# A change to a kernel

A Trainium2 kernel in raw Bass. Each change is traced through the code before it is run; then its result is given, and at the end why.

## The inputs

The reference program's inputs, by name, type and shape:

~~~text
x: float32 [8, 256, 1024]
itok_B_0_23: int32 [8]
itok_B_0_7: int32 [8]
L0_cond_W: float32 [1024, 1024]
L0_cond_b: float32 [1024]
L0_cond_lora_As: float32 [32, 1024, 16]
L0_cond_lora_Bs: float32 [32, 16, 1024]
L1_cond_W: float32 [1024, 1024]
L1_cond_Wr: float32 [8, 1024]
L1_cond_A: float32 [8, 16, 1024]
L1_cond_B: float32 [8, 1024, 16]
~~~

## The kernel

This version passes the check below. Parts that the changes do not touch are left out, as marked.

~~~python
from contextlib import ExitStack
import concourse.bass as bass
from concourse import mybir
F32 = mybir.dt.float32
F32R = mybir.dt.float32r
I32 = mybir.dt.int32
U32 = mybir.dt.uint32
ALU = mybir.AluOpType
ACT = mybir.ActivationFunctionType
P = 128
BANK = 512
LANG_BIAS = 5.0
SCALING = 32.0 / 16.0
def build(nc, x, adapter_ids, language_ids, w0, bias0, lora_a0, lora_b0, w1, w_router, lora_a1, lora_b1, out):
    BATCH, SEQ, D = x.shape
    SLOTS, _, R0 = lora_a0.shape
    E, R1, _ = lora_a1.shape
    O = w0.shape[0]
    TILES = BATCH * SEQ // P
    KT = D // P
    OT = O // P
    PER_BANK = BANK // P
    ER = E * R1
    AR = ER + E
    PIECES = 3
    PIECE = (O + 2 * R0) // PIECES
# ... lines 27 to 32 left out
    x1_scratch = nc.dram_tensor("x1_scratch", (P, D), F32, kind="Internal").ap()
    ctx = ExitStack()
    with ctx:
        def sb(name, shape, dt=F32):
            return ctx.enter_context(nc.sbuf_tensor(name, shape, dt))
        def pb(name, shape):
            return ctx.enter_context(nc.psum_tensor(name, shape, F32))
        def sem(name):
            return ctx.enter_context(nc.semaphore(name))
# ... lines 42 to 46 left out
        b0_raw = sb("b0_raw", [P, O])
# ... lines 48 to 50 left out
        x1_turned_rows, x1_turned_blocks = sb("x1_turned_rows", [P, D]), sb("x1_turned_blocks", [P, D])
        x1T_hi, x1T_lo = sb("x1T_hi", [P, KT, P], F32R), sb("x1T_lo", [P, KT, P], F32R)
        outs = sb("outs", [P, 2, O])
        stage = sb("stage", [P, 2, D])
# ... lines 55 to 84 left out
        g_bank = pb("g_bank", [P, BANK])
        ids_in = sem("ids_in")
        languages_in = sem("languages_in")
        bias_in = sem("bias_in")
        x_in = sem("x_in")
        x1_stored, x1_in = sem("x1_stored"), sem("x1_in")
        a0_in, b0_in = sem("a0_in"), sem("b0_in")
        raw_in = [sem(f"raw_in{s}") for s in range(3)]
        out_stored = [sem("out_stored_even"), sem("out_stored_odd")]
        ident_made, consts_made, b0_cleared = sem("ident_made"), sem("consts_made"), sem("b0_cleared")
        pool_step, b1_ordered = sem("pool_step"), sem("b1_ordered")
        one_added, w_lo_by_pool = sem("one_added"), sem("w_lo_by_pool")
        a0_split, b0_split, bias_split = sem("a0_split"), sem("b0_split"), sem("bias_split")
        b1_turned = sem("b1_turned")
        x0_used, x1_used = sem("x0_used"), sem("x1_used")
        h_summed, h_turned, y0_summed = sem("h_summed"), sem("h_turned"), sem("y0_summed")
        ar_summed, g_turned, y1_summed = sem("ar_summed"), sem("g_turned"), sem("y1_summed")
        w_hi_done, b1_hi_done = sem("w_hi_done"), sem("b1_hi_done")
        x_hi_done, x1_hi_done = sem("x_hi_done"), sem("x1_hi_done")
        h_part_done, hT_done, bias_hi_done = sem("h_part_done"), sem("hT_done"), sem("bias_hi_done")
        exp_done, g_hi_done, out_done = sem("exp_done"), sem("g_hi_done"), sem("out_done")
        w_turned, x_turned, x1_turned = sem("w_turned"), sem("x_turned"), sem("x1_turned")
        w_lo_by_dve, b1_lo_done = sem("w_lo_by_dve"), sem("b1_lo_done")
        x_lo_done, x1_lo_done = sem("x_lo_done"), sem("x1_lo_done")
        h_stacked, gap_done, gated_done, g_lo_done = sem("h_stacked"), sem("gap_done"), sem("gated_done"), sem("g_lo_done")
        setup_step, h_step, gate_step = sem("setup_step"), sem("h_step"), sem("gate_step")
        loads = ([("w0", t) for t in list(range(OT - 3, OT)) + list(range(OT - 3))] + [("a1", 0)] + [("w1", t) for t in range(OT - 2, OT)]
                 + [("router", 0)] + [("w1", t) for t in range(OT - 2)])
        B1_LOAD = len(loads)
        EARLY = OT + 1
        raw_slots = [stage[:, 0, :], outs[:, 0, :], x1_turned_rows[:, :]]
        turned_slots = [stage[:, 1, :], outs[:, 1, :], x1_turned_blocks[:, :]]
        def slot_of(u):
            return u % 3 if u < EARLY else (u - EARLY) % 2
        def last_user(u):
            before = [v for v in range(u) if slot_of(v) == slot_of(u)]
            return before[-1] if before else None
        def arrivals(u):
            return sum(16 if v == B1_LOAD else 64 for v in range(u + 1) if slot_of(v) == slot_of(u))
        def gets_one(u):
            return loads[u][0] in ("w0", "w1")
        def additions(u):
            return len([v for v in range(u + 1) if gets_one(v)])
        def loaded_through(names):
            return 1 + max(u for u, load in enumerate(loads) if load in names)
        pool_lows = ()
        def wait_split(engine, count):
            by_pool = len([u for u in range(count) if u in pool_lows])
            if count > by_pool:
                engine.wait_ge(w_lo_by_dve, count - by_pool)
            if by_pool:
                engine.wait_ge(w_lo_by_pool, by_pool)
        H0_AT, H1_AT, X1L_AT = OT - 3, OT + 2, OT + 3
        LATE = (3, OT - 2, OT, OT + 4)
        assert H0_AT < OT <= H1_AT < X1L_AT < B1_LOAD
        b1_staged, b1_rows = raw_slots[slot_of(B1_LOAD)], turned_slots[slot_of(B1_LOAD)]
        def in_place(blocks, ks=slice(0, KT)):
            return blocks.rearrange("p (b k j) -> p b k j", b=4, k=KT)[:, :, ks, :]
        def chunks(target, ks=slice(0, KT)):
            return target[:, ks, :].rearrange("p k (b j) -> p b k j", b=4)
        def weight_target(u, w):
            kind, t = loads[u]
            turned = turned_slots[slot_of(u)]
            if kind == "router":
                return w[1][:, :, O + ER:O + AR], turned[:, 0:KT * 32].rearrange("p (k j) -> p k j", k=KT)[:, :, 0:E]
            start = {"w0": t * P, "w1": t * P, "a1": O}[kind]
            return chunks(w[kind != "w0"][:, :, start:start + P]), in_place(turned)
        def b1_target(b1, g):
            return b1[:, :].rearrange("q (p j) -> q j p", j=OT)[:, g * PER_BANK:(g + 1) * PER_BANK, :]
        def b1_bank(g):
            return (h_bank, g_bank)[g][:, :].rearrange("p (k n) -> p k n", k=PER_BANK)
        block = ctx.enter_context(nc.Block())
        @block.sync
        def _(sp):
            def load_blocks(dst, src, arrived):
                for a in range(4):
                    sp.dma_start(dst[32 * a:32 * a + 32, :].rearrange("j (b n) -> j b n", b=4),
                                 src[:, D // 4 * a:D // 4 * (a + 1)].rearrange("(b j) n -> j b n", b=4)
                                 ).then_inc(arrived, 16)
            def load_weights(u):
                if last_user(u) is not None:
                    sp.wait_ge(w_turned, last_user(u) + 1)
                slot = raw_slots[slot_of(u)]
                arrived = raw_in[slot_of(u)]
                if u == B1_LOAD:
                    sp.dma_start(slot.rearrange("p (e n) -> p e n", e=E),
                                 lora_b1.rearrange("e (p j) r -> p e (j r)", p=P)).then_inc(arrived, 16)
                    return
                kind, t = loads[u]
                if kind == "router":
                    for a in range(4):
                        sp.dma_start(slot[32 * a:32 * a + E, 0:D // 4], w_router[:, D // 4 * a:D // 4 * (a + 1)]
                                     ).then_inc(arrived, 16)
                else:
                    rows = {"w0": w0, "w1": w1, "a1": a1_rows}[kind]
                    load_blocks(slot, rows[t * P:(t + 1) * P, :], arrived)
            def load_x(i):
                load_blocks(x_blocks[:, :], x_rows[bass.ds(i * P, P), :], x_in)
            def store_x1(i):
                sp.wait_ge(x1_turned, 2 * i + 2)
                sp.dma_start(x1_scratch, x1_turned_rows[:, :]).then_inc(x1_stored, 16)
            def place_x1(i):
                sp.wait_ge(x1_stored, 16 * (i + 1))
                load_blocks(x1_turned_blocks[:, :], x1_scratch, x1_in)
            def slot_id(b):
                return sp.value_load(adapters[0:1, bass.ds(b, 1)], min_val=0, max_val=SLOTS - 1)
            def load_a0(s):
                for a in range(4):
                    sp.dma_start(a0_raw[32 * a:32 * a + 32, :, :],
                                 lora_a0[bass.ds(s, 1), D // 4 * a:D // 4 * (a + 1), :].rearrange(
                                     "s (k c) r -> c (s k) r", k=KT)).then_inc(a0_in, 16)
            def load_b0(s):
                for q in range(4):
                    sp.dma_start(b0_raw[q * R0:(q + 1) * R0, :],
                                 lora_b0[bass.ds(s, 1), :, :].rearrange("s r o -> (s r) o")).then_inc(b0_in, 16)
            def store_out(i, slot):
                sp.wait_ge(out_done, 2 * (i + 1))
                sp.dma_start(out_rows[bass.ds(i * P, P), :], outs[:, slot, :]).then_inc(out_stored[slot], 16)
            sp.dma_start(adapters[0:1, :], adapter_ids.rearrange("(a b) -> a b", a=1)).then_inc(ids_in, 16)
            load_x(0)
            for u in range(3):
                load_weights(u)
            sp.wait_ge(ids_in, 16)
            first_id = slot_id(0)
            load_a0(first_id)
            for u in range(3, OT - 2):
                load_weights(u)
            load_b0(first_id)
            sp.wait_ge(b0_cleared, 1)
            for row in (64, 96):
                sp.dma_start(b0_raw[row:row + 1, :], bias0.rearrange("(a b) -> a b", a=1)).then_inc(bias_in, 16)
            for u in range(OT - 2, OT):
                load_weights(u)
            sp.dma_start(languages[:, :], language_ids.rearrange("(a b) -> a b", a=1).to_broadcast([P, BATCH])
                         ).then_inc(languages_in, 16)
            sp.wait_ge(x_turned, 1)
            load_x(1)
            for u in range(OT, OT + 3):
                load_weights(u)
            store_x1(0)
            load_weights(OT + 3)
            wait_split(sp, EARLY)
            place_x1(0)
            for u in range(OT + 4, B1_LOAD + 1):
                load_weights(u)
            for slot in range(2):
                sp.sem_inc(out_stored[slot], 16)
            with sp.Fori(1, TILES // 2) as n:
                s = slot_id(n)
                sp.wait_ge(a0_split, n)
                load_a0(s)
                sp.wait_ge(b0_split, n)
                load_b0(s)
                for slot in range(2):
                    i = 2 * n + slot
                    sp.wait_ge(x_turned, i)
                    load_x(i)
                    store_x1(i - 1)
# ... lines 243 to 248 left out
            for slot in range(2):
                sp.wait_ge(out_stored[slot], 16 * (TILES // 2 + 1))
        @block.gpsimd
        def _(pool):
            steps = [0]
            def link(ins):
                steps[0] += 1
                ins.then_inc(pool_step, 1)
                pool.wait_ge(pool_step, steps[0])
            link(nc.gpsimd.memset(ident[:, :], 0.0))
            nc.gpsimd.affine_select(out=ident[:, :], in_=ident[:, :], compare_op=ALU.not_equal, fill=1.0, base=0,
                                    pattern=[[-1, P]], channel_multiplier=1).then_inc(ident_made, 1)
            pool.wait_ge(ident_made, 1)
            nc.gpsimd.memset(b0_raw[:, :], 0.0).then_inc(b0_cleared, 1)
            pool.wait_ge(b0_cleared, 1)
            link(nc.gpsimd.memset(one[:, :], 1.0))
            link(nc.gpsimd.memset(h_stack[:, :, :], 0.0))
            link(nc.gpsimd.memset(h_stack[:, 2:4, 0:1], 1.0))
            nc.gpsimd.iota(experts[:, :], pattern=[[1, E]], base=0, channel_multiplier=0,
                           allow_small_or_imprecise_dtypes=True).then_inc(consts_made, 1)
            pool.wait_ge(consts_made, 1)
            def split_a0(b, done):
                pool.wait_ge(a0_in, 64 * (b + 1))
                nc.gpsimd.tensor_tensor(out=a0[:, :, 0:R0], in0=a0_raw[:, :, :],
                                        in1=one[:, :].rearrange("p (a b) -> p a b", a=1).to_broadcast([P, KT, R0]),
                                        op=ALU.mult).then_inc(pool_step, 1)
                pool.wait_ge(pool_step, done)
                nc.gpsimd.tensor_tensor(out=a0[:, :, R0:2 * R0], in0=a0_raw[:, :, :],
                                        in1=a0[:, :, 0:R0].bitcast(F32), op=ALU.subtract).then_inc(a0_split, 1)
                pool.wait_ge(a0_split, b + 1)
            def high_b0(b, done):
                pool.wait_ge(b0_in, 64 * (b + 1))
                nc.gpsimd.tensor_tensor(out=b0[0:64, :], in0=b0_raw[0:64, :], in1=one[0:64, :].to_broadcast([64, O]),
                                        op=ALU.mult).then_inc(pool_step, 1)
                pool.wait_ge(pool_step, done)
            def low_b0(b):
                nc.gpsimd.tensor_tensor(out=b0[32:64, :], in0=b0_raw[32:64, :],
                                        in1=b0[32:64, :].bitcast(F32), op=ALU.subtract).then_inc(b0_split, 1)
                pool.wait_ge(b0_split, b + 1)
            def x_low(i):
                for bank in range(2):
                    ks = slice(bank * PER_BANK, (bank + 1) * PER_BANK)
                    pool.wait_ge(x_hi_done, 2 * i + bank + 1)
                    nc.gpsimd.tensor_tensor(out=chunks(xT_lo, ks), in0=in_place(x_turned_blocks[:, :], ks),
                                            in1=chunks(xT_hi, ks).bitcast(F32), op=ALU.subtract).then_inc(x_lo_done, 1)
                    pool.wait_ge(x_lo_done, 2 * i + bank + 1)
            def add_one(u):
                t = loads[u][1]
                pool.wait_ge(raw_in[slot_of(u)], arrivals(u))
                group = slice(32 * (t // 2), 32 * (t // 2) + 32)
                first = raw_slots[slot_of(u)][group, 128 * (t % 2):128 * (t % 2) + 32]
                diagonal = bass.AP(tensor=first.tensor, offset=first.offset,
                                   ap=[list(first.ap[0]), [D // 4 + 32, 4], [1, 32]])
                ones = ident[group, group].rearrange("p (a n) -> p a n", a=1).to_broadcast([32, 4, 32])
                nc.gpsimd.tensor_tensor(out=diagonal, in0=diagonal, in1=ones, op=ALU.add).then_inc(one_added, 1)
                pool.wait_ge(one_added, additions(u))
            def low_weights(u):
                pool.wait_ge(w_hi_done, u + 1)
                lo, src = weight_target(u, (w0_lo, w1_lo))
                hi, _ = weight_target(u, (w0_hi, w1_hi))
                nc.gpsimd.tensor_tensor(out=lo, in0=src, in1=hi.bitcast(F32), op=ALU.subtract).then_inc(w_lo_by_pool, 1)
                pool.wait_ge(w_lo_by_pool, len([v for v in pool_lows if v <= u]))
            for u in range(3):
                add_one(u)
            split_a0(0, steps[0] + 1)
            for u in range(3, OT - 2):
                add_one(u)
            high_b0(0, steps[0] + 2)
            add_one(OT - 2)
            low_b0(0)
            add_one(OT - 1)
            pool.wait_ge(bias_hi_done, 1)
            nc.gpsimd.tensor_tensor(out=b0[96:128, :], in0=b0_raw[96:128, :],
                                    in1=b0[96:128, :].bitcast(F32), op=ALU.subtract).then_inc(bias_split, 1)
            pool.wait_ge(bias_split, 1)
            for u in range(OT, B1_LOAD):
                if gets_one(u):
                    add_one(u)
                if u in pool_lows:
                    low_weights(u)
            pool.wait_ge(raw_in[slot_of(B1_LOAD)], arrivals(B1_LOAD))
            wait_split(pool, last_user(B1_LOAD) + 1)
            nc.gpsimd.tensor_copy(b1_rows.rearrange("p (j e r) -> p e j r", j=OT, e=E),
                                  b1_staged.rearrange("p (e j r) -> p e j r", e=E, j=OT)).then_inc(b1_ordered, 1)
            pool.wait_ge(b1_ordered, 1)
            base = steps[0] + 2
            with pool.Fori(1, TILES // 2) as n:
                pool.wait_ge(h_summed, 2 * n)
                split_a0(n, 2 * n + (base - 1))
                x_low(2 * n)
                pool.wait_ge(y0_summed, PIECES * 2 * n)
                high_b0(n, 2 * n + base)
                low_b0(n)
                x_low(2 * n + 1)
        @block.tensor
        def _(pe):
            def turn_b1():
                pe.wait_ge(b1_ordered, 1)
                for g in range(2):
                    for k in range(PER_BANK):
                        j = g * PER_BANK + k
                        last = nc.tensor.transpose(b1_bank(g)[:, k, :], b1_rows[:, j * P:(j + 1) * P], ident[:, :])
                    last.then_inc(b1_turned, 1)
            def base0(i, piece):
                start = piece * PIECE
                low_end = min(start + PIECE, O)
                last_piece = piece == PIECES - 1
                bank = acc0[:, piece, :]
                for k in range(KT):
                    nc.tensor.matmul(bank[:, 0:PIECE], xT_hi[:, k, :], w0_hi[:, k, start:start + PIECE],
                                     start=(k == 0), stop=False)
                    nc.tensor.matmul(bank[:, 0:low_end - start], xT_hi[:, k, :], w0_lo[:, k, start:low_end],
                                     start=False, stop=False)
                    last = nc.tensor.matmul(bank[:, 0:PIECE], xT_lo[:, k, :], w0_hi[:, k, start:start + PIECE],
                                            start=False, stop=last_piece and k == KT - 1)
                if last_piece:
                    last.then_inc(h_summed, 1)
                if piece == 1:
                    last.then_inc(x0_used, 1)
            def tile_ready(i, b):
                pe.wait_ge(x_lo_done, 2 * i + 2)
                pe.wait_ge(x1_turned, 2 * i)
                pe.wait_ge(a0_split, b + 1)
            def base1(j, piece):
                last_piece = piece == PIECES - 1
                if last_piece:
                    pe.wait_ge(x1_lo_done, 2 * j + 2)
                    if not (isinstance(j, int) and j == 0):
                        pe.wait_ge(out_done, 2 * j)
                start, end = piece * PIECE1, min((piece + 1) * PIECE1, O + AR)
                for k in range(KT):
                    for x_part, w_part in ((x1T_hi, w1_hi), (x1T_hi, w1_lo), (x1T_lo, w1_hi)):
                        final = k == KT - 1 and x_part is x1T_lo
                        last = nc.tensor.matmul(acc1[:, piece, 0:end - start], x_part[:, k, :],
                                                w_part[:, k, start:end], start=(k == 0 and w_part is w1_hi and x_part is x1T_hi),
                                                stop=last_piece and final)
                if last_piece:
                    last.then_inc(ar_summed, 1)
                if piece == 1:
                    last.then_inc(x1_used, 1)
            def turn_h(i):
                pe.wait_ge(h_stacked, i + 1)
                nc.tensor.transpose(h_bank[:, 0:P], h_stack[:, :, :].rearrange("p a b -> p (a b)"),
                                    ident[:, :]).then_inc(h_turned, 1)
            def lora0(i, b):
                pe.wait_ge(hT_done, i + 1)
                pe.wait_ge(b0_split, b + 1)
                pe.wait_ge(bias_split, 1)
                for piece in (PIECES - 1, 0, 1):
                    start, end = piece * PIECE, min((piece + 1) * PIECE, O)
                    nc.tensor.matmul(acc0[:, piece, 0:end - start], hT[:, :], b0[:, start:end], start=False,
                                     stop=True, skip_group_check=(piece == PIECES - 1)).then_inc(y0_summed, 1)
            def turn_g(j):
                pe.wait_ge(gated_done, j + 1)
                nc.tensor.transpose(g_bank[:, 0:P], gated[:, :], ident[:, :]).then_inc(g_turned, 1)
            def lora1(j):
                pe.wait_ge(g_lo_done, j + 1)
                for piece in (PIECES - 1, 0, 1):
                    start, end = piece * PIECE1, min((piece + 1) * PIECE1, O)
                    for g_part, b_part in ((gT_hi, b1_hi), (gT_hi, b1_lo), (gT_lo, b1_hi)):
                        final = g_part is gT_lo
                        last = nc.tensor.matmul(acc1[:, piece, 0:end - start], g_part[:, :], b_part[:, start:end],
                                                start=False, stop=final, skip_group_check=(piece == PIECES - 1))
                    last.then_inc(y1_summed, 1)
            pe.wait_ge(ident_made, 1)
            pe.wait_ge(x_lo_done, 2)
            pe.wait_ge(a0_split, 1)
            for piece in (2, 0, 1):
                tiles = range(piece * PIECE // P, min((piece + 1) * PIECE - 1, O - 1) // P + 1)
                wait_split(pe, loaded_through([("w0", t) for t in tiles]))
                base0(0, piece)
                if piece == 0:
                    turn_h(0)
            lora0(0, 0)
            tile_ready(1, 0)
            base0(1, 2)
            base0(1, 0)
            turn_h(1)
            base0(1, 1)
            lora0(1, 0)
            turn_b1()
            for piece in (2, 0, 1):
                tiles = range(piece * PIECE1 // P, min((piece + 1) * PIECE1 - 1, O - 1) // P + 1)
                wait_split(pe, loaded_through([("w1", t) for t in tiles] + [("a1", 0), ("router", 0)]))
                base1(0, piece)
            pe.wait_ge(b1_lo_done, 2)
            turn_g(0)
            with pe.Fori(1, TILES // 2) as n:
                for s in range(2):
                    i = 2 * n + s
                    tile_ready(i, n)
                    base0(i, 2)
                    lora1(i - 2)
                    base0(i, 0)
# ... lines 443 to 456 left out
        def _(act):
            def copy(dst, src, scale=1.0):
                return nc.scalar.activation(dst, src, ACT.Copy, scale=scale)
            def high_weights(lo, hi):
                for u in range(lo, hi):
                    act.wait_ge(w_turned, u + 1)
                    dst, src = weight_target(u, (w0_hi, w1_hi))
                    copy(dst, src).then_inc(w_hi_done, 1)
            def b1_highs():
                for g in range(2):
                    act.wait_ge(b1_turned, g + 1)
                    copy(b1_target(b1_hi, g), b1_bank(g)).then_inc(b1_hi_done, 1)
            def x_highs(i):
                act.wait_ge(x_turned, i + 1)
                if not (isinstance(i, int) and i == 0):
                    act.wait_ge(x0_used, i)
                for bank in range(2):
                    ks = slice(bank * PER_BANK, (bank + 1) * PER_BANK)
                    copy(chunks(xT_hi, ks), in_place(x_turned_blocks[:, :], ks)).then_inc(x_hi_done, 1)
            def x1_highs(i):
                act.wait_ge(x1_in, 64 * (i + 1))
                if not (isinstance(i, int) and i == 0):
                    act.wait_ge(x1_used, i)
                for bank in range(2):
                    ks = slice(bank * PER_BANK, (bank + 1) * PER_BANK)
                    copy(chunks(x1T_hi, ks), in_place(x1_turned_blocks[:, :], ks)).then_inc(x1_hi_done, 1)
            def y_out(j, slot, stores_before):
                act.wait_ge(out_stored[slot], 16 * (stores_before + 1))
                cols = slice((PIECES - 1) * PIECE1, O)
                act.wait_ge(y1_summed, 3 * j + 1)
                copy(outs[:, slot, cols], acc1[:, PIECES - 1, 0:O - (PIECES - 1) * PIECE1]).then_inc(out_done, 1)
                cols = slice(0, 2 * PIECE1)
                act.wait_ge(y1_summed, 3 * j + 3)
                copy(outs[:, slot, cols].rearrange("p (c n) -> p c n", c=2), acc1[:, 0:2, 0:PIECE1]
                     ).then_inc(out_done, 1)
            def h_low_part(i):
                act.wait_ge(h_summed, i + 1)
                copy(h_part[:, :], h_sum[:, R0:2 * R0], scale=SCALING).then_inc(h_part_done, 1)
            def exp_gap(j):
                act.wait_ge(gap_done, j + 1)
                nc.scalar.activation(top_exp[:, :], top_gap[:, :], ACT.Exp).then_inc(exp_done, 1)
            def h_out(i):
                act.wait_ge(h_turned, i + 1)
                copy(hT[:, :], h_bank[:, 0:P]).then_inc(hT_done, 1)
            def g_high(j):
                act.wait_ge(g_turned, j + 1)
                copy(gT_hi[:, :], g_bank[:, 0:P]).then_inc(g_hi_done, 1)
            x_highs(0)
            high_weights(0, H0_AT + 1)
            h_low_part(0)
            act.wait_ge(bias_in, 32)
            copy(b0[64:128, :], b0_raw[64:128, :]).then_inc(bias_hi_done, 1)
            h_out(0)
            high_weights(OT - 2, OT)
            x_highs(1)
            high_weights(OT, H1_AT + 1)
            h_low_part(1)
            high_weights(H1_AT + 1, X1L_AT + 1)
            h_out(1)
            x1_highs(0)
            high_weights(X1L_AT + 1, B1_LOAD)
            b1_highs()
            with act.Fori(1, TILES // 2) as n:
                for s in range(2):
                    i = 2 * n + s
                    x_highs(i)
# ... lines 523 to 534 left out
            y_out(TILES - 1, 1, TILES // 2 - 1)
        @block.vector
        def _(dve):
            def turn_weights(u):
                if gets_one(u):
                    dve.wait_ge(one_added, additions(u))
                else:
                    dve.wait_ge(raw_in[slot_of(u)], arrivals(u))
                if last_user(u) is not None:
                    wait_split(dve, last_user(u) + 1)
                size = KT * 32 if loads[u][0] == "router" else D
                nc.vector.transpose(turned_slots[slot_of(u)][:, 0:size], raw_slots[slot_of(u)][:, 0:size]
                                    ).then_inc(w_turned, 1)
            def low_weights(u):
                if u in pool_lows:
                    return
                dve.wait_ge(w_hi_done, u + 1)
                lo, src = weight_target(u, (w0_lo, w1_lo))
                hi, _ = weight_target(u, (w0_hi, w1_hi))
                nc.vector.tensor_tensor(out=lo, in0=src, in1=hi.bitcast(F32), op=ALU.subtract).then_inc(w_lo_by_dve, 1)
            def weights(lo, hi):
                for u in range(lo, hi):
                    if u + 1 < B1_LOAD and u + 1 not in LATE:
                        turn_weights(u + 1)
                    low_weights(u)
            def x_lows(i):
                for bank in range(2):
                    ks = slice(bank * PER_BANK, (bank + 1) * PER_BANK)
                    dve.wait_ge(x_hi_done, 2 * i + bank + 1)
                    nc.vector.tensor_tensor(out=chunks(xT_lo, ks), in0=in_place(x_turned_blocks[:, :], ks),
                                            in1=chunks(xT_hi, ks).bitcast(F32), op=ALU.subtract).then_inc(x_lo_done, 1)
            def b1_lows():
                for g in range(2):
                    dve.wait_ge(b1_hi_done, g + 1)
                    nc.vector.tensor_tensor(out=b1_target(b1_lo, g), in0=b1_bank(g),
                                            in1=b1_target(b1_hi, g).bitcast(F32), op=ALU.subtract
                                            ).then_inc(b1_lo_done, 1)
            def x1_lows(i):
                for bank in range(2):
                    ks = slice(bank * PER_BANK, (bank + 1) * PER_BANK)
                    dve.wait_ge(x1_hi_done, 2 * i + bank + 1)
                    nc.vector.tensor_tensor(out=chunks(x1T_lo, ks), in0=in_place(x1_turned_blocks[:, :], ks),
                                            in1=chunks(x1T_hi, ks).bitcast(F32), op=ALU.subtract
                                            ).then_inc(x1_lo_done, 1)
            def stack_h(i):
                dve.wait_ge(h_part_done, i + 1)
                nc.vector.scalar_tensor_tensor(out=h_nat[:, :], in0=h_sum[:, 0:R0], scalar=SCALING,
                                               in1=h_part[:, :], op0=ALU.mult, op1=ALU.add).then_inc(h_step, 1)
                twice = h_nat[:, :].rearrange("p (a r) -> p a r", a=1).to_broadcast([P, 2, R0])
                dve.wait_ge(h_step, 2 * i + 1)
                nc.vector.tensor_copy(h_stack[:, 0:2, 0:R0].bitcast(F32R), twice).then_inc(h_step, 1)
                dve.wait_ge(h_step, 2 * i + 2)
                nc.vector.tensor_tensor(out=h_stack[:, 0:2, R0:2 * R0], in0=twice, in1=h_stack[:, 0:2, 0:R0],
                                        op=ALU.subtract).then_inc(h_stacked, 1)
            def set_language_bias():
                dve.wait_ge(languages_in, 16)
                dve.wait_ge(consts_made, 1)
                nc.vector.tensor_copy(languages_f[:, :], languages[:, :]).then_inc(setup_step, 1)
                dve.wait_ge(setup_step, 1)
                nc.vector.tensor_tensor(
                    out=language_bias[:, :, :],
                    in0=experts[:, :].rearrange("p (a e) -> p a e", a=1).to_broadcast([P, BATCH, E]),
                    in1=languages_f[:, :].rearrange("p (b a) -> p b a", a=1).to_broadcast([P, BATCH, E]),
                    op=ALU.is_equal).then_inc(setup_step, 1)
                dve.wait_ge(setup_step, 2)
                nc.vector.tensor_scalar(language_bias[:, :, :], language_bias[:, :, :], LANG_BIAS, None,
                                        ALU.mult).then_inc(setup_step, 1)
                dve.wait_ge(setup_step, 3)
            GATE_STEPS = 12
            def gate(j, b):
                step = [0]
                def mark(ins):
                    step[0] += 1
                    ins.then_inc(gate_step, 1)
                def link(ins):
                    mark(ins)
                    dve.wait_ge(gate_step, GATE_STEPS * j + step[0])
                dve.wait_ge(ar_summed, j + 1)
                link(nc.vector.tensor_tensor(out=logits[:, :], in0=ar_sum[:, ER:AR],
                                             in1=language_bias[:, bass.ds(b, 1), :].rearrange("p a e -> p (a e)"),
# ... lines 615 to 620 left out
                mark(nc.vector.tensor_copy(top_index_f[:, :], top_index[:, 0:2]))
                dve.wait_ge(exp_done, j + 1)
                link(nc.vector.tensor_scalar(exp_sum[:, :], top_exp[:, :], 1.0, None, ALU.add))
                link(nc.vector.reciprocal(exp_inv[:, :], exp_sum[:, :]))
# ... lines 625 to 639 left out
            def turn_x(i):
                dve.wait_ge(x_in, 64 * (i + 1))
                if not (isinstance(i, int) and i == 0):
                    dve.wait_ge(x_lo_done, 2 * i)
                nc.vector.transpose(x_turned_blocks[:, :], x_blocks[:, :]).then_inc(x_turned, 1)
            def turn_x1(i):
                if not (isinstance(i, int) and i == 0):
                    dve.wait_ge(x1_stored, 16 * i)
                cols = slice((PIECES - 1) * PIECE, O)
                dve.wait_ge(y0_summed, 3 * i + 1)
                nc.vector.transpose(x1_turned_rows[:, cols], acc0[:, PIECES - 1, 0:O - (PIECES - 1) * PIECE]
                                    ).then_inc(x1_turned, 1)
                cols = slice(0, 2 * PIECE)
                dve.wait_ge(y0_summed, 3 * i + 3)
                nc.vector.transpose(x1_turned_rows[:, cols].rearrange("p (c n) -> p c n", c=2),
                                    acc0[:, 0:2, 0:PIECE]).then_inc(x1_turned, 1)
            def g_low(j):
                dve.wait_ge(g_hi_done, j + 1)
                nc.vector.tensor_tensor(out=gT_lo[:, :], in0=g_bank[:, 0:P], in1=gT_hi[:, :].bitcast(F32),
                                        op=ALU.subtract).then_inc(g_lo_done, 1)
            turn_x(0)
            turn_weights(0)
            x_lows(0)
            weights(0, 3)
            turn_weights(3)
            weights(3, H0_AT + 1)
            dve.wait_ge(consts_made, 1)
            stack_h(0)
            turn_weights(OT - 2)
            weights(OT - 2, OT)
            turn_x(1)
            turn_weights(OT)
            x_lows(1)
            dve.wait_ge(w_turned, EARLY)
            turn_x1(0)
            weights(OT, H1_AT + 1)
            stack_h(1)
            weights(H1_AT + 1, X1L_AT + 1)
            x1_lows(0)
            turn_weights(X1L_AT + 1)
            weights(X1L_AT + 1, B1_LOAD)
            set_language_bias()
            b1_lows()
# ... lines 683 to 697 left out
_INS = ["x", "itok_B_0_23", "itok_B_0_7", "L0_cond_W", "L0_cond_b", "L0_cond_lora_As", "L0_cond_lora_Bs",
        "L1_cond_W", "L1_cond_Wr", "L1_cond_A", "L1_cond_B"]
def kernel(**inputs):
# ... lines 701 to 706 left out
    for name in _INS:
        a = _np.ascontiguousarray(inputs[name])
        arrays[f"in_{name}"] = a
        args.append(nc.dram_tensor(f"in_{name}", a.shape, _mybir.dt.from_np(a.dtype), kind="ExternalInput").ap())
    shape = inputs["x"].shape
    args.append(nc.dram_tensor("out_y", shape, _mybir.dt.float32, kind="ExternalOutput").ap())
# ... lines 713 to 716 left out
~~~

## The check

Each version is built for the chip and then run in the instruction-level simulator with its race detector on. The run must end, and the outputs must be finite and agree with the reference within bounds. A version can fail by a data race, a semaphore race, a deadlock, NaN or inf, wrong values, a read of memory that it has not written, or a refusal by the build. The simulator fills memory that was never written with NaN and refuses most reads of bytes that still belong to an earlier tile.

## Change 1, to the kernel above

~~~diff
--- before.py
+++ after.py
@@ -89,7 +89,8 @@
         x_in = sem("x_in")
         x1_stored, x1_in = sem("x1_stored"), sem("x1_in")
         a0_in, b0_in = sem("a0_in"), sem("b0_in")
-        raw_in = [sem(f"raw_in{s}") for s in range(3)]
+        pair_in = [sem("pair_in_stage"), sem("pair_in_outs")]
+        single_in = [sem("single_in_even"), sem("single_in_odd")]
         out_stored = [sem("out_stored_even"), sem("out_stored_odd")]
         ident_made, consts_made, b0_cleared = sem("ident_made"), sem("consts_made"), sem("b0_cleared")
         pool_step, b1_ordered = sem("pool_step"), sem("b1_ordered")
@@ -108,43 +109,55 @@
         x_lo_done, x1_lo_done = sem("x_lo_done"), sem("x1_lo_done")
         h_stacked, gap_done, gated_done, g_lo_done = sem("h_stacked"), sem("gap_done"), sem("gated_done"), sem("g_lo_done")
         setup_step, h_step, gate_step = sem("setup_step"), sem("h_step"), sem("gate_step")
-        loads = ([("w0", t) for t in list(range(OT - 3, OT)) + list(range(OT - 3))] + [("a1", 0)] + [("w1", t) for t in range(OT - 2, OT)]
+        loads = ([("w0", t) for t in (6, 7, 4, 5, 2, 3, 0, 1)] + [("a1", 0)] + [("w1", t) for t in range(OT - 2, OT)]
                  + [("router", 0)] + [("w1", t) for t in range(OT - 2)])
         B1_LOAD = len(loads)
-        EARLY = OT + 1
-        raw_slots = [stage[:, 0, :], outs[:, 0, :], x1_turned_rows[:, :]]
-        turned_slots = [stage[:, 1, :], outs[:, 1, :], x1_turned_blocks[:, :]]
-        def slot_of(u):
-            return u % 3 if u < EARLY else (u - EARLY) % 2
-        def last_user(u):
-            before = [v for v in range(u) if slot_of(v) == slot_of(u)]
-            return before[-1] if before else None
-        def arrivals(u):
-            return sum(16 if v == B1_LOAD else 64 for v in range(u + 1) if slot_of(v) == slot_of(u))
+        x1_buffers = [x1_turned_rows[:, :], x1_turned_blocks[:, :]]
+        def raw_slot(u):
+            return (stage if u >= OT or u // 2 % 2 == 0 else outs)[:, u % 2, :]
+        def turned_slot(u):
+            return x1_buffers[u % 2] if u < OT else outs[:, u % 2, :]
+        def wait_raw_free(engine, u):
+            if u < OT:
+                if u >= 4:
+                    engine.wait_ge(w_turned, u - 2)
+            else:
+                engine.wait_ge(w_turned, OT - 2 if u < OT + 2 else u - 1)
+        def wait_raw(engine, u):
+            if u < OT:
+                engine.wait_ge(pair_in[u // 2 % 2], 64 * (u // 4 + 1))
+            else:
+                before = (u - OT) // 2
+                engine.wait_ge(single_in[u % 2], 64 * before + (16 if u == B1_LOAD else 64))
+        def wait_turned_free(engine, u):
+            if OT <= u < OT + 2:
+                engine.wait_ge(w_turned, u - 1)
+            elif u >= 2:
+                wait_split(engine, u - 1)
         def gets_one(u):
             return loads[u][0] in ("w0", "w1")
         def additions(u):
             return len([v for v in range(u + 1) if gets_one(v)])
         def loaded_through(names):
             return 1 + max(u for u, load in enumerate(loads) if load in names)
-        pool_lows = ()
+        pool_lows = (2, 5, 9, 12, 14, 16)
         def wait_split(engine, count):
             by_pool = len([u for u in range(count) if u in pool_lows])
             if count > by_pool:
                 engine.wait_ge(w_lo_by_dve, count - by_pool)
             if by_pool:
                 engine.wait_ge(w_lo_by_pool, by_pool)
-        H0_AT, H1_AT, X1L_AT = OT - 3, OT + 2, OT + 3
-        LATE = (3, OT - 2, OT, OT + 4)
+        H0_AT, H1_AT, X1L_AT = OT - 3, OT + 2, OT + 5
+        LATE = (OT + 6,)
         assert H0_AT < OT <= H1_AT < X1L_AT < B1_LOAD
-        b1_staged, b1_rows = raw_slots[slot_of(B1_LOAD)], turned_slots[slot_of(B1_LOAD)]
+        b1_staged, b1_rows = raw_slot(B1_LOAD), turned_slot(B1_LOAD)
         def in_place(blocks, ks=slice(0, KT)):
             return blocks.rearrange("p (b k j) -> p b k j", b=4, k=KT)[:, :, ks, :]
         def chunks(target, ks=slice(0, KT)):
             return target[:, ks, :].rearrange("p k (b j) -> p b k j", b=4)
         def weight_target(u, w):
             kind, t = loads[u]
-            turned = turned_slots[slot_of(u)]
+            turned = turned_slot(u)
             if kind == "router":
                 return w[1][:, :, O + ER:O + AR], turned[:, 0:KT * 32].rearrange("p (k j) -> p k j", k=KT)[:, :, 0:E]
             start = {"w0": t * P, "w1": t * P, "a1": O}[kind]
@@ -162,10 +175,9 @@
                                  src[:, D // 4 * a:D // 4 * (a + 1)].rearrange("(b j) n -> j b n", b=4)
                                  ).then_inc(arrived, 16)
             def load_weights(u):
-                if last_user(u) is not None:
-                    sp.wait_ge(w_turned, last_user(u) + 1)
-                slot = raw_slots[slot_of(u)]
-                arrived = raw_in[slot_of(u)]
+                wait_raw_free(sp, u)
+                slot = raw_slot(u)
+                arrived = single_in[u % 2]
                 if u == B1_LOAD:
                     sp.dma_start(slot.rearrange("p (e n) -> p e n", e=E),
                                  lora_b1.rearrange("e (p j) r -> p e (j r)", p=P)).then_inc(arrived, 16)
@@ -178,6 +190,14 @@
                 else:
                     rows = {"w0": w0, "w1": w1, "a1": a1_rows}[kind]
                     load_blocks(slot, rows[t * P:(t + 1) * P, :], arrived)
+            def load_pair(u):
+                wait_raw_free(sp, u + 1)
+                t = loads[u][1]
+                pair = (stage, outs)[u // 2 % 2]
+                for a in range(4):
+                    sp.dma_start(pair[32 * a:32 * a + 32, :, :].rearrange("j s (b n) -> j (s b) n", b=4),
+                                 w0[t * P:(t + 2) * P, D // 4 * a:D // 4 * (a + 1)].rearrange(
+                                     "(b j) n -> j b n", b=8)).then_inc(pair_in[u // 2 % 2], 16)
             def load_x(i):
                 load_blocks(x_blocks[:, :], x_rows[bass.ds(i * P, P), :], x_in)
             def store_x1(i):
@@ -202,30 +222,29 @@
                 sp.dma_start(out_rows[bass.ds(i * P, P), :], outs[:, slot, :]).then_inc(out_stored[slot], 16)
             sp.dma_start(adapters[0:1, :], adapter_ids.rearrange("(a b) -> a b", a=1)).then_inc(ids_in, 16)
             load_x(0)
-            for u in range(3):
-                load_weights(u)
+            load_pair(0)
             sp.wait_ge(ids_in, 16)
             first_id = slot_id(0)
             load_a0(first_id)
-            for u in range(3, OT - 2):
-                load_weights(u)
+            load_pair(2)
+            sp.wait_ge(b0_cleared, 1)
             load_b0(first_id)
-            sp.wait_ge(b0_cleared, 1)
             for row in (64, 96):
                 sp.dma_start(b0_raw[row:row + 1, :], bias0.rearrange("(a b) -> a b", a=1)).then_inc(bias_in, 16)
-            for u in range(OT - 2, OT):
-                load_weights(u)
+            load_pair(4)
+            load_pair(6)
             sp.dma_start(languages[:, :], language_ids.rearrange("(a b) -> a b", a=1).to_broadcast([P, BATCH])
                          ).then_inc(languages_in, 16)
             sp.wait_ge(x_turned, 1)
             load_x(1)
-            for u in range(OT, OT + 3):
+            for u in range(OT, OT + 4):
                 load_weights(u)
             store_x1(0)
-            load_weights(OT + 3)
-            wait_split(sp, EARLY)
+            for u in range(OT + 4, OT + 6):
+                load_weights(u)
+            wait_split(sp, OT)
             place_x1(0)
-            for u in range(OT + 4, B1_LOAD + 1):
+            for u in range(OT + 6, B1_LOAD + 1):
                 load_weights(u)
             for slot in range(2):
                 sp.sem_inc(out_stored[slot], 16)
@@ -294,9 +313,9 @@
                     pool.wait_ge(x_lo_done, 2 * i + bank + 1)
             def add_one(u):
                 t = loads[u][1]
-                pool.wait_ge(raw_in[slot_of(u)], arrivals(u))
+                wait_raw(pool, u)
                 group = slice(32 * (t // 2), 32 * (t // 2) + 32)
-                first = raw_slots[slot_of(u)][group, 128 * (t % 2):128 * (t % 2) + 32]
+                first = raw_slot(u)[group, 128 * (t % 2):128 * (t % 2) + 32]
                 diagonal = bass.AP(tensor=first.tensor, offset=first.offset,
                                    ap=[list(first.ap[0]), [D // 4 + 32, 4], [1, 32]])
                 ones = ident[group, group].rearrange("p (a n) -> p a n", a=1).to_broadcast([32, 4, 32])
@@ -308,15 +327,19 @@
                 hi, _ = weight_target(u, (w0_hi, w1_hi))
                 nc.gpsimd.tensor_tensor(out=lo, in0=src, in1=hi.bitcast(F32), op=ALU.subtract).then_inc(w_lo_by_pool, 1)
                 pool.wait_ge(w_lo_by_pool, len([v for v in pool_lows if v <= u]))
-            for u in range(3):
-                add_one(u)
+            add_one(0)
+            add_one(1)
             split_a0(0, steps[0] + 1)
-            for u in range(3, OT - 2):
-                add_one(u)
+            add_one(2)
+            add_one(3)
+            low_weights(2)
+            add_one(4)
+            add_one(5)
+            add_one(6)
+            add_one(7)
+            low_weights(5)
             high_b0(0, steps[0] + 2)
-            add_one(OT - 2)
             low_b0(0)
-            add_one(OT - 1)
             pool.wait_ge(bias_hi_done, 1)
             nc.gpsimd.tensor_tensor(out=b0[96:128, :], in0=b0_raw[96:128, :],
                                     in1=b0[96:128, :].bitcast(F32), op=ALU.subtract).then_inc(bias_split, 1)
@@ -324,10 +347,10 @@
             for u in range(OT, B1_LOAD):
                 if gets_one(u):
                     add_one(u)
-                if u in pool_lows:
-                    low_weights(u)
-            pool.wait_ge(raw_in[slot_of(B1_LOAD)], arrivals(B1_LOAD))
-            wait_split(pool, last_user(B1_LOAD) + 1)
+                if u - 1 in pool_lows:
+                    low_weights(u - 1)
+            wait_raw(pool, B1_LOAD)
+            wait_turned_free(pool, B1_LOAD)
             nc.gpsimd.tensor_copy(b1_rows.rearrange("p (j e r) -> p e j r", j=OT, e=E),
                                   b1_staged.rearrange("p (e j r) -> p e j r", e=E, j=OT)).then_inc(b1_ordered, 1)
             pool.wait_ge(b1_ordered, 1)
@@ -349,7 +372,7 @@
                         j = g * PER_BANK + k
                         last = nc.tensor.transpose(b1_bank(g)[:, k, :], b1_rows[:, j * P:(j + 1) * P], ident[:, :])
                     last.then_inc(b1_turned, 1)
-            def base0(i, piece):
+            def base0(i, piece, end_of_tile=1):
                 start = piece * PIECE
                 low_end = min(start + PIECE, O)
                 last_piece = piece == PIECES - 1
@@ -363,7 +386,7 @@
                                             start=False, stop=last_piece and k == KT - 1)
                 if last_piece:
                     last.then_inc(h_summed, 1)
-                if piece == 1:
+                if piece == end_of_tile:
                     last.then_inc(x0_used, 1)
             def tile_ready(i, b):
                 pe.wait_ge(x_lo_done, 2 * i + 2)
@@ -413,11 +436,11 @@
             pe.wait_ge(ident_made, 1)
             pe.wait_ge(x_lo_done, 2)
             pe.wait_ge(a0_split, 1)
-            for piece in (2, 0, 1):
+            for piece in (2, 1, 0):
                 tiles = range(piece * PIECE // P, min((piece + 1) * PIECE - 1, O - 1) // P + 1)
                 wait_split(pe, loaded_through([("w0", t) for t in tiles]))
-                base0(0, piece)
-                if piece == 0:
+                base0(0, piece, end_of_tile=0)
+                if piece == 1:
                     turn_h(0)
             lora0(0, 0)
             tile_ready(1, 0)
@@ -426,11 +449,12 @@
             turn_h(1)
             base0(1, 1)
             lora0(1, 0)
-            turn_b1()
             for piece in (2, 0, 1):
                 tiles = range(piece * PIECE1 // P, min((piece + 1) * PIECE1 - 1, O - 1) // P + 1)
                 wait_split(pe, loaded_through([("w1", t) for t in tiles] + [("a1", 0), ("router", 0)]))
                 base1(0, piece)
+                if piece == 0:
+                    turn_b1()
             pe.wait_ge(b1_lo_done, 2)
             turn_g(0)
             with pe.Fori(1, TILES // 2) as n:
@@ -506,13 +530,15 @@
             h_low_part(0)
             act.wait_ge(bias_in, 32)
             copy(b0[64:128, :], b0_raw[64:128, :]).then_inc(bias_hi_done, 1)
+            high_weights(H0_AT + 1, OT)
             h_out(0)
-            high_weights(OT - 2, OT)
+            high_weights(OT, OT + 1)
             x_highs(1)
-            high_weights(OT, H1_AT + 1)
+            high_weights(OT + 1, H1_AT + 1)
             h_low_part(1)
-            high_weights(H1_AT + 1, X1L_AT + 1)
+            high_weights(H1_AT + 1, X1L_AT - 1)
             h_out(1)
+            high_weights(X1L_AT - 1, X1L_AT + 1)
             x1_highs(0)
             high_weights(X1L_AT + 1, B1_LOAD)
             b1_highs()
@@ -539,11 +565,10 @@
                 if gets_one(u):
                     dve.wait_ge(one_added, additions(u))
                 else:
-                    dve.wait_ge(raw_in[slot_of(u)], arrivals(u))
-                if last_user(u) is not None:
-                    wait_split(dve, last_user(u) + 1)
+                    wait_raw(dve, u)
+                wait_turned_free(dve, u)
                 size = KT * 32 if loads[u][0] == "router" else D
-                nc.vector.transpose(turned_slots[slot_of(u)][:, 0:size], raw_slots[slot_of(u)][:, 0:size]
+                nc.vector.transpose(turned_slot(u)[:, 0:size], raw_slot(u)[:, 0:size]
                                     ).then_inc(w_turned, 1)
             def low_weights(u):
                 if u in pool_lows:
@@ -660,19 +685,15 @@
             turn_x(0)
             turn_weights(0)
             x_lows(0)
-            weights(0, 3)
-            turn_weights(3)
-            weights(3, H0_AT + 1)
+            weights(0, H0_AT + 1)
             dve.wait_ge(consts_made, 1)
             stack_h(0)
-            turn_weights(OT - 2)
-            weights(OT - 2, OT)
+            weights(H0_AT + 1, OT)
             turn_x(1)
-            turn_weights(OT)
+            weights(OT, OT + 1)
             x_lows(1)
-            dve.wait_ge(w_turned, EARLY)
             turn_x1(0)
-            weights(OT, H1_AT + 1)
+            weights(OT + 1, H1_AT + 1)
             stack_h(1)
             weights(H1_AT + 1, X1L_AT + 1)
             x1_lows(0)
~~~

### Trace

**Step 1. The hunks.**
- Semaphores: `raw_in` (3) becomes `pair_in` (2) and `single_in` (2).
- `loads`: the w0 order becomes 6,7,4,5,2,3,0,1. New helpers are `raw_slot`, `turned_slot`, `wait_raw_free`, `wait_raw` and `wait_turned_free`. `pool_lows` is filled, and `X1L_AT`/`LATE` move.
- sync: `load_pair` is added, `load_b0` moves behind `b0_cleared`, and the loads around `store_x1(0)`/`place_x1(0)` shift.
- gpsimd: `add_one` uses the helpers; lows 2 and 5 run early, the other pool lows one trip late.
- tensor: the tile 0 piece order becomes 2,1,0 with `end_of_tile=0`; `turn_b1` moves after layer 1 piece 0.
- scalar and vector: the order of highs, lows and turns changes; `dve.wait_ge(w_turned, EARLY)` goes.

**Step 2. Numbers.** Eight w0 tiles give OT=8, so O=D=1024, KT=8 and R0=16, and PIECE=1056/3=352. Loads are 0..7 w0, 8 a1, 9 and 10 w1 tiles 6 and 7, 11 router, 12..17 w1 tiles 0..5, B1_LOAD=18. H0_AT=5, H1_AT=10, X1L_AT=13, LATE=(14,). The assert 5<8<=10<13<18 holds.

**Step 3. Does `load_pair` put the right tile in each slot?** The destination `"j s (b n) -> j (s b) n"` is [32, 8, 256]; s steps 1024 and b steps 256, so they merge. The source with b=8 splits 256 rows into 8 blocks of 32: the first four are tile t, the next four t+1. Pairs 0,2,4,6 take t=6,4,2,0 and alternate stage, outs, stage, outs, as `raw_slot` does. The shapes agree.

**Step 4. Raw buffers.** Pair 4 calls `wait_raw_free(5)`, so w_turned >= 3; reusing stage needs 2. Pair 6 waits for 5, and outs needs 4. Both are stricter than needed. Load 8 waits for 6 (stage 0 was read by turn 4), load 9 for 6 (turn 5, exact). Load 10 waits for 9 (turn 8), load 18 for 17 (turn 16). No reuse is early. The router fills only some rows of stage 1; load 9 wrote the rest, so `turn_weights(11)` reads written bytes.

**Step 5. Arrival counts.** Pairs: 64 for u=0..3, 128 for u=4..7. Pair 4 is issued only after turns whose `add_one` already met 64, so no foreign increment meets that wait. Singles: 8 and 9 at 64, 10 and 11 at 128, 16 and 17 at 320; load 18 is 64*5+16=336, matching five loads plus one DMA. The Trainium skill's DMA page warns about two DMAs in flight on one semaphore; here every wait takes the full sum, and the next load on it follows w_turned.

**Step 6. Turned buffers.** For u=2..7 and u>=10, `wait_split(u - 1)` covers low u-2, which itself waited on the high. u=8 writes outs 0, whose last use was raw 6: w_turned >= 7 closes it. u=9 waits for 8, covering raw 7. u=10 waits for lows 0..8: 2 by pool, 7 by DVE (0,1,3,4,6,7,8). B1 writes outs 0 after `wait_split(17)`, covering low 16.

**Step 7. Is `turn_x1(0)` safe without its removed wait?** That wait protected the raw a1 load in x1_turned_rows. Now the buffer holds turned 0,2,4,6. `turn_x1(0)` waits y0_summed >= 1. PE reaches `lora0(0, 0)` only after piece 0, whose tiles 0..2 give `loaded_through` = 8, that is w_lo_by_dve >= 6 and w_lo_by_pool >= 2. All eight lows, and the highs before them, are then complete, low 6 on the same engine included. x1_turned_blocks, written by `place_x1(0)`, is covered by `wait_split(sp, OT)`.

**Step 8. Start of the pipeline: any cycle?** DVE: turn 0, x lows, turn 1, low 0, turn 2, low 1, turn 3, then turn 4, which needs pool low 2 and addition 5. Pool: add 2, add 3, low 2 (needs w_hi_done 3 from turn 2), add 4, whose pair needs turn 2. Pool's add 6 needs pair 6, hence turn 4, which needs add 4 and low 2: both earlier. Low 5 needs turn 5, fed by add 5. Then turn 7 needs low 5. `stack_h(0)` needs piece 2, lows 0..3, and `h_low_part(0)` after highs 0..5. PE piece 1 waits for lows 0..5, then `turn_h(0)`. The chain advances.

**Step 9. The middle.** DVE: turn 7, low 6, turn 8, low 7, `turn_x(1)`, turn 9, low 8. ACT: highs 6 and 7, `h_out(0)`, high 8, `x_highs(1)`, highs 9 and 10. Turn 9 needs add 9, behind `high_b0`, `low_b0` and `bias_hi_done`, all fed early. `x_highs(1)` needs x0_used, now from piece 0, the last one of tile 0, so xT is not overwritten early. Turn 11 needs pool low 9, which follows add 10; load 10 needs only turn 8. `store_x1(0)` stands before load 12, and turn 12 comes after `turn_x1(0)`.

**Step 10. The end.** `weights(11, 14)` does turn 12, low 11, turn 13, low 13; 14 is skipped and turned after `x1_lows(0)`. Turn 14 needs load 14, issued after `place_x1(0)`, which DVE already passed. High 12 follows `h_out(1)`, fed by `stack_h(1)`, earlier on DVE. Turn 16 needs low 14, after add 15; load 15 needs turn 13. Add 17 needs load 17 and w_turned 16, that is turn 15; low 16 then follows. Each turn occurs once.

**Step 11. `turn_b1` placement.** It overwrites h_bank; PE has passed hT_done >= 2 in `lora0(1, 0)`, so ACT's read is complete. It waits b1_ordered, which needs no later PE work. Piece 1 then waits for all 18 lows, none of which waits on b1. b1_rows moved to outs 0; ACT's `b1_highs` waits b1_turned 2 before its loop, where the printed order places the first output writes.

**Step 12. Operands on GpSimd.** `low_weights` has all operands in SBUF, with the same four-dimensional views and F32R output as `x_low`. It uses no PSUM, which the Trainium skill's PSUM page forbids to GpSimd. The pool lows are w0 and w1 tiles only. pool_step still counts 4 links, so 5 and 6 remain right.

**Step 13. `load_b0`.** It now follows `sp.wait_ge(b0_cleared, 1)`, so the memset is complete; the bias rows 64 and 96 are disjoint from rows 0..63.

**Step 14. Left-out lines.** Loop bodies of four engines and parts of `gate` and `kernel` are unseen; whether any uses a removed name cannot be told.

**Step 15. Weighing.** No fault was found. The riskiest new access is `turn_x1(0)` over x1_turned_rows, closed by `wait_split(pe, loaded_through(...))` ahead of y0_summed. The forecast is a pass.

Verdict before the run: it passes the check (chance of passing: 86 in 100).

### Result

The version passed the check.

## Why change 1 passed

A near version failed with a data race:

~~~text
RaceCondition: Single-core race (core 0)
WRITE(b0_raw) without proper synchronization with prior op WRITE(b0_raw) which is Pool instruction #8, but this WRITE is only synchronized with Pool instructions through #4. The current op is SDMA packets on HWDGE queue of SP (qSPDynamicHW) engines 0,1,2,3,4,5,6,7,8,9,10,11,12,13,14,15 (#17 on engine 0).
Prior Instruction I-344 :  PL Memset wait:S[ident_made]>=1 out=[dt.float32@b0_raw_set:[[1024, 128], [1, 1024]]] mode=Const constant=0  update:S[b0_cleared]++1
[cut]
~~~

From that version to this one:

~~~diff
--- before.py
+++ after.py
@@ -228,6 +228,6 @@
             load_a0(first_id)
             load_pair(2)
+            sp.wait_ge(b0_cleared, 1)
             load_b0(first_id)
-            sp.wait_ge(b0_cleared, 1)
             for row in (64, 96):
                 sp.dma_start(b0_raw[row:row + 1, :], bias0.rearrange("(a b) -> a b", a=1)).then_inc(bias_in, 16)
~~~

The easiest place to break is the zero fill of `b0_raw`. Pool runs `nc.gpsimd.memset(b0_raw[:, :], 0.0).then_inc(b0_cleared, 1)` over all 128 partitions, while SP's `load_b0` writes rows 0 to 63 by DMA. Both are writes from different queues, so a semaphore must order them; the message reports that this synchronization was missing.

Here `sp.wait_ge(b0_cleared, 1)` stands before `load_b0(first_id)`. In the near version it stood after. `load_pair(2)` calls `wait_raw_free(sp, 3)`, which waits for nothing because 3 is below 4, so no wait on SP reached the memset. The message says so: the prior write is the Memset, Pool instruction #8, and the DMA is ordered only through #4. It does not name the DMA; `load_b0` is likely, since the bias writes already had the wait ahead of them.

The original kernel had the same order of the two lines and passed: `load_weights(5)`, issued before `load_b0`, waits `w_turned` 3. Those turns wait on `one_added`, and Pool's first `add_one` comes after `pool.wait_ge(b0_cleared, 1)`. Replacing those loads by `load_pair(2)` removed that indirect order, and the moved wait restores it directly.

On a chip. No chip run of this version is shown, and a pass in the simulator leaves that open.

The trace in hindsight. The forecast was right. Step 13 decided the place shown by the near version: `load_b0` behind the cleared memset, bias rows apart from 0..63. It did not say that the old order had come through `w_turned`, and Step 15 ranked `turn_x1(0)` as the riskiest access instead. Step 11's "waits for all 18 lows" needs `PIECE1`, whose definition is left out, and its last sentence leans on the partly hidden loop of the scalar engine. The pass settles Step 14's doubt about removed names, and the deadlock questions of Steps 8 to 10 as far as the simulator runs them.

To carry over. When a change replaces or regroups loads on a queue, list what their waits ordered indirectly, such as a memset on another engine before a later DMA into the same buffer, and check that a wait still stands before that DMA.
